# A change to a kernel

A Trainium2 kernel in raw Bass. Each change is traced through the code before it is run; then its result is given, and at the end why.

## The inputs

From the reference program:

~~~python
kernel_name = 'mk_early_fusion_d1_tok_img1024_r4_4797b3'
~~~

The reference program's inputs, by name, type and shape:

~~~text
x: float32 [16, 3, 96, 96]
txt: float32 [16, 128, 256]
L0_tok_W_lin: float32 [256, 768]
L0_tok_b_lin: float32 [256]
L0_tok_class_token: float32 [1, 1, 256]
L0_tok_position_embeddings: float32 [1, 37, 256]
L0_attn_Wq: float32 [256, 256]
L0_attn_Wk: float32 [256, 64]
L0_attn_Wv: float32 [256, 64]
L0_attn_Wo: float32 [256, 256]
L0_ffn_w1: float32 [1024, 256]
L0_ffn_conv_w: float32 [1024, 1, 3]
L0_ffn_conv_b: float32 [1024]
L0_ffn_w2: float32 [256, 1024]
~~~

## The kernel

This version passes the check below. Parts that the changes do not touch are left out, as marked.

~~~python
import numpy as np
from contextlib import ExitStack
import concourse.bass as bass
from concourse import mybir
F32 = mybir.dt.float32
BF16 = mybir.dt.bfloat16
F32R = mybir.dt.float32r
U16 = mybir.dt.uint16
ALU = mybir.AluOpType
ACT = mybir.ActivationFunctionType
AX = mybir.AxisListType
B = 16
CH, IMG, PATCH = 3, 96, 16
GRID = IMG // PATCH
NPATCH = GRID * GRID
TXT = 128
SEQ = 1 + NPATCH + TXT
D = 256
HQ, HKV, HD = 16, 4, 16
REP = HQ // HKV
HALF_WINDOW = 32
HID = 1024
LN_EPS = 1e-5
QMAX = 127.0
CLIP_MIN = 1e-5
PAIRS = B // 2
T = 2 * SEQ
NT = 3
TT = T // NT
KD = D // 128
MH = HID // 128
QB = 30
NB = T // QB
QP = REP * QB
KW = QB + 2 * HALF_WINDOW
SLOTS = 4
GROUPS = [range(g, min(g + SLOTS, NB)) for g in range(0, NB, SLOTS)]
VSTRIDE = 2 * HD
QK = HKV * HD
QGROUPS = REP + 1
KROWS = 2 * CH * PATCH
HALFP = PATCH // 2
NTOK = B * NPATCH
TOKT = -(-NTOK // 128)
LAST_TOK = NTOK - 128 * (TOKT - 1)
MAGIC = 12582912.0
NEG = -1e30
def key_start(j):
    return min(max(QB * j - HALF_WINDOW, 0), T - KW)
C_ID = 0
C_SEL = C_ID + 128
C_ROPE = C_SEL + HKV
C_KVM = C_ROPE + NT * 2 * HD
C_ONE = C_KVM + HKV
C_END = C_ONE + 128
STEP = 12
EMBED, NORM1 = 0, 1
TURN_XN, PROJECT_QK, ROPE = 2, 3, 3
TURN_Q = (5, 6, 7, 8, 9, 9)
PROJECT_V = (8, 10)
V_SPLIT = 8
SCORES = 10
TURN_P, CONTEXT = SCORES + 1, SCORES + 2
CTX_END = [CONTEXT + js[-1] for js in GROUPS]
PICK = [t + 1 for t in CTX_END]
TURN_INV = [t + 2 for t in PICK[:-1]] + [PICK[-1] + 1]
PROJECT_OUT = TURN_INV[-1] + 1
NORM2 = PROJECT_OUT + NT
TURN_XQ = NORM2 + 3
UP = TURN_XQ + 1
TURN_Y, SILU = UP + 2, UP + 3
SCALES2 = SILU + MH
DOWN = SCALES2 + 1
class Counts:
    def __init__(self, eng, n, loads=1):
        self.eng, self.n, self.per_load, self.known, self.older = eng, n, 16 * loads, {}, None
    def value(self, factor, less=0):
# ... lines 78 to 86 left out
    def pair(self):
        return self.value(1)
    @property
    def dma(self):
        return self.value(16)
    @property
    def loads(self):
        return self.value(self.per_load)
    def block(self, j):
        return self.value(NB, NB - 1 - j)
    def quarter(self, q):
        return self.value(MH // 2, MH // 2 - 1 - q)
    def tile(self, m):
        return self.value(MH, MH - 1 - m)
def in_flight(eng, pairs, loads=1):
    ages = [None if n is None else Counts(eng, n, loads) for n in pairs]
    for young, old in zip(ages, ages[1:]):
        if young is not None:
            young.older = old
    return ages
def due(ages, slot, start, count=1):
    times = [(n, slot + STEP * age - start) for age, n in enumerate(ages) if n is not None]
    return [(n, k) for n, k in times if 0 <= k < count]
def run_pairs(eng, step, loads=1):
    step(in_flight(eng, [1], loads))
    step(in_flight(eng, [2, 1], loads))
    step(in_flight(eng, [3, 2, 1], loads))
    with eng.Fori(1, PAIRS - 2) as i:
        step(in_flight(eng, [i + 3, i + 2, i + 1, i], loads))
    step(in_flight(eng, [None, PAIRS, PAIRS - 1, PAIRS - 2], loads))
    step(in_flight(eng, [None, None, PAIRS, PAIRS - 1], loads))
    step(in_flight(eng, [None, None, None, PAIRS], loads))
def constants():
    c = np.zeros((128, C_END), np.float32)
# ... lines 121 to 143 left out
def build(nc, x, txt, w_lin, b_lin, cls, pos, wq, wk, wv, wo, w1, conv_w, conv_b, w2, consts, maskbits, out):
    with ExitStack() as ctx:
        def sb(name, shape, dt=F32):
            return ctx.enter_context(nc.sbuf_tensor(name, shape, dt))
        def sem(name):
            return ctx.enter_context(nc.semaphore(name))
        def sems(name, n):
            return [sem(f"{name}{k}") for k in range(n)]
        tok_dram = nc.dram_tensor("tok_scratch", (NTOK, D), F32, kind="Internal").ap()
# ... lines 153 to 158 left out
        mask_sb = sb("mask_sb", [QP, NB * KW], U16)
        mask_v = mask_sb[:, :].bitcast(BF16).rearrange("p (j k) -> p j k", j=NB)
        identb = sb("identb", [128, 128], BF16)
# ... lines 162 to 166 left out
        w1T = sb("w1T", [128, KD, HID], BF16)
        w2T = sb("w2T", [128, MH, D], BF16)
# ... lines 169 to 185 left out
        w1q, at = carve(early, at, 128, [MH, D], BF16)
        w2q, at = carve(early, at, 128, [2, HID], BF16)
        wlin, at = carve(early, at, 128, [2, CH * PATCH * PATCH])
        wlT, at = carve(early, at, KROWS, [HALFP, D])
        tokp, at = carve(early, at, 128, [TOKT, D])
# ... lines 191 to 193 left out
        img = shared[0:KROWS, :]
# ... lines 195 to 243 left out
        osb, at = carve(shared, at, TT, [NT, D])
        am2 = sb("am2", [TT, 5, NT])
        gmax = sb("gmax", [TT, MH // 2, NT])
        gqT = sb("gqT", [128, 2, MH * TT], BF16)
        banks = [ctx.enter_context(nc.psum_tensor(f"bank{k}", [128, 512], F32)) for k in range(8)]
        S_BANK, PT_BANK, C_BANK, N_BANK, F_BANK, Z_BANK, YT_BANK, G_BANK = banks
        LAST_Q = 2 * NT - 1
        consts_in, maskbits_in, wts_in, wo_in, w12_in, wlin_in, img_in, cls_in, tok_out = (sem(s) for s in (
            "consts_in", "maskbits_in", "wts_in", "wo_in", "w12_in", "wlin_in", "img_in", "cls_in", "tok_out"))
        zeroed = sem("zeroed")
        identb_made = sem("identb_made")
        wl_turned, wl_kept = sem("wl_turned"), sem("wl_kept")
        tok_summed, tok_kept = sem("tok_summed"), sem("tok_kept")
        w_absed, w_sumall, w_scaled, w_ternary, w_turned, w_kept = (sem(s) for s in (
            "w_absed", "w_sumall", "w_scaled", "w_ternary", "w_turned", "w_kept"))
        setup_chain = sem("setup_chain")
        hin_loaded, embedded = sem("hin_loaded"), sem("embedded")
        h0_young_in, h0_in, h1_old_in = sem("h0_young_in"), sem("h0_in"), sem("h1_old_in")
        stats1, aggr1, var1, rstd1, xn_made = sem("stats1"), sem("aggr1"), sem("var1"), sem("rstd1"), sem("xn_made")
        mean_rstd1, neg_mean1 = sem("mean_rstd1"), sem("neg_mean1")
        xnT_turned, xnT_kept = sems("xnT_turned", KD), sems("xnT_kept", KD)
        qk_done, qk_kept, q_split = sems("qk_done", NT), sems("qk_kept", NT), sems("q_split", NT)
        rope_parts, roped, q_high = (sems(s, NT) for s in ("rope_parts", "roped", "q_high"))
        v_done, v_kept = sems("v_done", 2), sems("v_kept", 2)
# ... lines 268 to 271 left out
        NG = len(GROUPS)
        ctx_done, ctx_kept = sems("ctx_done", NG), sems("ctx_kept", NG)
        sums_picked, sums_inv, inv_spread, inv_turned, ctx_normed = (sems(s, NG) for s in (
            "sums_picked", "sums_inv", "inv_spread", "inv_turned", "ctx_normed"))
        wo_done, h1_made = sems("wo_done", NT), sems("h1_made", NT)
        stats2, aggr2, var2, rstd2, xn2_made = sem("stats2"), sem("aggr2"), sem("var2"), sem("rstd2"), sem("xn2_made")
        max1, clip1, inv1, scale1, diag_made = sem("max1"), sem("clip1"), sem("inv1"), sem("scale1"), sem("diag_made")
        x_rounded, xq_made = sem("x_rounded"), sem("xq_made")
        xqT_turned, xqT_kept, sT_done, sT_kept = sem("xqT_turned"), sem("xqT_kept"), sem("sT_done"), sem("sT_kept")
        up_done, dequanted, mid_tap, left_tap, conv_done, y_turned, tanhed, silued = (sem(s) for s in (
            "up_done", "dequanted", "mid_tap", "left_tap", "conv_done", "y_turned", "tanhed", "silued"))
        two_maxed, max2, clip2, inv2, scale2 = sem("two_maxed"), sem("max2"), sem("clip2"), sem("inv2"), sem("scale2")
        g_rounded, gq_made = sems("g_rounded", NT), sems("gq_made", NT)
        gqT_turned, gqT_kept, down_done = sems("gqT_turned", NT), sems("gqT_kept", NT), sems("down_done", NT)
        ffn_added, undo2 = sems("ffn_added", NT), sem("undo2")
        stored = sem("stored")
        LOADS_PER_PAIR = 6
        WEIGHT_LOADS = KD * REP + 4
        out_v = out.rearrange("(n b) s d -> n (b s) d", b=2).rearrange("n (t p) d -> n p t d", t=NT)
        txt_v = txt.rearrange("(n b) s d -> n b s d", b=2)
        tok_v = tok_dram.rearrange("(n b s) d -> n b s d", b=2, s=NPATCH)
        first2 = SEQ - TT
        txt0 = 1 + NPATCH
        n00 = TT - txt0
        n10 = TT - first2 - txt0
        def wait_apart(eng, semaphore, value):
            eng.wait_ge(zeroed, 1)
            eng.wait_ge(semaphore, value)
        block = ctx.enter_context(nc.Block())
        @block.sync
        def _(sp):
            sp.dma_start(wlin[:, :, :], w_lin.rearrange("(t p) f -> p t f", p=128)).then_inc(wlin_in, 16)
            sp.dma_start(cst[:, :], consts).then_inc(consts_in, 16)
            xv = x.rearrange("b c (hp py) w -> c py b hp w", py=PATCH)
            for c in range(CH):
                for half in range(2):
                    r0 = 2 * c * PATCH + half
                    o0 = HALFP * (1 - half)
                    dst = img[r0:r0 + 2 * PATCH - 1:2, o0:o0 + B * GRID * IMG].rearrange("p (b h w) -> p b h w", b=B, h=GRID)
                    for hp_row in range(GRID):
                        sp.dma_start(dst[:, :, hp_row, :], xv[c][:, :, hp_row, :]).then_inc(img_in, 16)
            sp.dma_start(blin[:, :], b_lin.unsqueeze(0).to_broadcast([128, D])).then_inc(cls_in, 16)
            sp.wait_ge(zeroed, 1)
            sp.dma_start(base[0:1 + NPATCH, 0, :], pos[0, :, :]).then_inc(cls_in, 16)
            sp.dma_start(base[first2:first2 + 1 + NPATCH, 1, :], pos[0, :, :]).then_inc(cls_in, 16)
            sp.dma_start(hin[0:1, 0, :], cls[0, :, :]).then_inc(cls_in, 16)
            sp.dma_start(hin[first2:first2 + 1, 1, :], cls[0, :, :]).then_inc(cls_in, 16)
            for kv in range(HKV):
                sp.dma_start(wo_sb[VSTRIDE * kv:VSTRIDE * kv + HD, :, :],
                             wo[kv * REP * HD:(kv + 1) * REP * HD, :].rearrange("(r h) d -> h r d", r=REP)
                             ).then_inc(wo_in, 16)
            sp.sem_inc(stored, 16)
            def load(i):
                parts = [
                    (hin[txt0:TT, 0, :], txt_v[i, 0, 0:n00, :]),
                    (hin[0:first2, 1, :], txt_v[i, 0, n00:TXT, :]),
                    (hin[first2 + txt0:TT, 1, :], txt_v[i, 1, 0:n10, :]),
                    (hin[0:TT, 2, :], txt_v[i, 1, n10:TXT, :]),
                    (hin[1:txt0, 0, :], tok_v[i, 0, :, :]),
                    (hin[first2 + 1:first2 + txt0, 1, :], tok_v[i, 1, :, :]),
                ]
                for dst, src in parts:
                    sp.dma_start(dst, src).then_inc(hin_loaded, 16)
            sp.wait_ge(tok_out, 16 * 2)
            load(0)
            def step(ages, nxt):
                young, att, ffn, leaving = (ages + [None] * 3)[:4]
                if nxt is not None:
                    sp.wait_ge(embedded, young.pair)
                    load(nxt)
                if att is not None:
                    if ffn is not None:
                        sp.wait_ge(h1_made[NT - 1], ffn.pair)
                    sp.wait_ge(h0_young_in, att.dma)
                    sp.dma_start(h0[:, :, :], h0_young[:, :, :]).then_inc(h0_in, 16)
                if young is not None:
                    sp.wait_ge(embedded, young.pair)
                    if att is not None:
                        sp.wait_ge(h0_in, att.dma)
                    sp.dma_start(h0_young[:, :, :], emb[:, :, :]).then_inc(h0_young_in, 16)
                if ffn is not None:
                    sp.wait_ge(h1_made[NT - 1], ffn.pair)
                    if leaving is not None:
                        sp.wait_ge(ffn_added[NT - 1], leaving.pair)
                    sp.dma_start(h1_old[:, :, :], h1[:, :, :]).then_inc(h1_old_in, 16)
                if leaving is not None:
                    sp.wait_ge(ffn_added[NT - 1], leaving.pair)
                    sp.dma_start(out_v[leaving.pair - 1], osb[:, :, :]).then_inc(stored, 16)
# ... lines 360 to 363 left out
            for n in range(PAIRS - 3, PAIRS + 1):
                step(in_flight(sp, [n + 3 - k if n + 3 - k <= PAIRS else None for k in range(4)]), None)
            sp.wait_ge(stored, 16 * (PAIRS + 1))
        @block.gpsimd
        def _(pool):
# ... lines 369 to 371 left out
            nc.gpsimd.memset(hp[:, :, :, :], 0.0)
            nc.gpsimd.memset(half_neg[:, :], -0.5).then_inc(zeroed, 1)
            pool.dma_start(w1n[:, :, :], w1.rearrange("(m p) d -> p m d", p=128)).then_inc(w12_in, 16)
            pool.dma_start(w2n[:, :, :], w2.rearrange("(t p) h -> p t h", p=128)).then_inc(w12_in, 16)
            pool.wait_ge(zeroed, 2)
            nc.gpsimd.memset(vw[:, :, :, HD:HD + 1], 1.0).then_inc(zeroed, 1)
            pool.dma_start(mask_sb[:, :], maskbits).then_inc(maskbits_in, 16)
            wq_v = wq.rearrange("(k p) (kv r h) -> k r p kv h", p=128, r=REP, h=HD)
            for k in range(KD):
                for r in range(REP):
                    pool.dma_start(wqk[:, k, r * HKV * HD:(r + 1) * HKV * HD].rearrange("p (kv h) -> p kv h", h=HD),
                                   wq_v[k, r]).then_inc(wts_in, 16)
            pool.dma_start(wqk[:, :, HQ * HD:], wk.rearrange("(k p) n -> p k n", p=128)).then_inc(wts_in, 16)
            pool.dma_start(wv_sb[:, :, :], wv.rearrange("(k p) n -> p k n", p=128)).then_inc(wts_in, 16)
            pool.dma_start(cw[:, :, :], conv_w.rearrange("(m p) o k -> p m (o k)", p=128)).then_inc(wts_in, 16)
            pool.dma_start(cb[:, :], conv_b.rearrange("(m p) -> p m", p=128), allow_slow_non_contiguous=True).then_inc(wts_in, 16)
            pool.wait_ge(tok_kept, TOKT)
            full = 128 * (TOKT - 1)
            pool.dma_start(tok_dram[0:full, :].rearrange("(t p) d -> p t d", p=128),
                           tokp[:, 0:TOKT - 1, :]).then_inc(tok_out, 16)
            pool.dma_start(tok_dram[full:NTOK, :], tokp[0:LAST_TOK, TOKT - 1, :]).then_inc(tok_out, 16)
            pool.wait_ge(cls_in, 16 * 5)
            def embed(n):
                pool.wait_ge(hin_loaded, n.loads)
                if n.older is not None:
                    pool.wait_ge(h0_young_in, n.older.dma)
                nc.gpsimd.tensor_tensor(emb[:, :, :], hin[:, :, :], base[:, :, :], ALU.add).then_inc(embedded, 1)
            def rstd(n, var, ve, rs, done):
                pool.wait_ge(var, n.pair)
                nc.gpsimd.tensor_tensor(rs[:, :], ve[:, :], half_neg[:, :], ALU.pow).then_inc(done, 1)
# ... lines 402 to 451 left out
            def spread_inv(n, k):
                cnt = len(GROUPS[k])
                pool.wait_ge(sums_inv[k], n.pair)
                nc.gpsimd.tensor_tensor(
# ... lines 456 to 458 left out
                    ALU.mult).then_inc(inv_spread[k], 1)
            def step(ages):
                for s in range(STEP):
                    for n, _ in due(ages, s, EMBED):
                        embed(n)
                        rstd(n, var1, ve1, rs1, rstd1)
                    for n, _ in due(ages, s, NORM2):
                        rstd(n, var2, ve2, rs2, rstd2)
                    for n, _ in due(ages, s, NORM1):
                        norm1(n)
                    for k in range(NG):
                        for n, _ in due(ages, s, PICK[k]):
                            spread_inv(n, k)
                    for n, _ in due(ages, s, NORM2 + 1):
                        quant_x(n)
                    for n, t in due(ages, s, SCALES2, NT):
                        quant_g(n, t)
                    for n, t in due(ages, s, ROPE, NT):
                        rope(n, t)
            run_pairs(pool, step, LOADS_PER_PAIR)
        @block.scalar
        def _(act):
            for s in range(4):
                act.wait_ge(wl_turned, s + 1)
                dt, px = s // 2, 4 * (s % 2)
                nc.scalar.copy(wlT[:, px:px + 4, dt * 128:(dt + 1) * 128],
                               banks[s][0:KROWS, :].rearrange("p (x d) -> p x d", x=4)).then_inc(wl_kept, 1)
            for s in range(4):
                act.wait_ge(w_turned, s + 1)
                src = banks[4 + s][:, :].bitcast(BF16)
                if s < 2:
                    dst = w1T[:, s, :]
                else:
                    t = s - 2
                    dst = w2T[:, :, t * 128:(t + 1) * 128]
                    src = src.rearrange("p (m d) -> p m d", m=MH)
                nc.scalar.copy(dst, src).then_inc(w_kept, 1)
            act.wait_ge(wts_in, 16 * WEIGHT_LOADS)
            act.wait_ge(zeroed, 3)
            def keep_xnT(n, k):
                act.wait_ge(xnT_turned[k], n.pair)
                nc.scalar.copy(xnT[:, k, :], F_BANK[:, 0:T]).then_inc(xnT_kept[k], 1)
            def keep_qk(n, t):
                act.wait_ge(qk_done[t], n.pair)
                nc.scalar.copy(qk[:, t, :], F_BANK[0:TT, 0:QGROUPS * QK]).then_inc(qk_kept[t], 1)
            def keep_v(n, part):
                j0, j1 = ((0, V_SPLIT), (V_SPLIT, NB))[part]
                act.wait_ge(v_done[part], n.pair)
                nc.scalar.copy(vw[:, j0:j1, :, 0:HD],
                               F_BANK[0:KW, 0:(j1 - j0) * QK].rearrange("p (j k h) -> p j k h", k=HKV, h=HD)
                               ).then_inc(v_kept[part], 1)
            def keep_q(n, load):
                t, dst = load // 2, (q_hl, q_lh)[load % 2]
                act.wait_ge(qT_turned[load], n.pair)
                nc.scalar.copy(dst[:, t * TT:(t + 1) * TT, :].bitcast(F32R),
                               (S_BANK if load == LAST_Q else F_BANK)[:, 0:REP * TT].rearrange("p (r c) -> p c r", r=REP)
                               ).then_inc(qT_kept[load], 1)
            def keep_k(n):
                act.wait_ge(kT_turned, n.pair)
                for kv in range(HKV):
                    o = nc.scalar.activation(kbd[:, kv, :].bitcast(F32R), F_BANK[:, 0:T], ACT.Copy,
                                             scale=kvmask[:, kv:kv + 1])
                o.then_inc(kbd_kept, 1)
            def keep_mid(n):
                act.wait_ge(sT_done, n.pair)
                nc.scalar.copy(sT[:, :], YT_BANK[:, 0:T]).then_inc(sT_kept, 1)
                act.wait_ge(xqT_turned, n.pair)
                nc.scalar.copy(xqT[:, :, :],
                               Z_BANK[:, :].bitcast(BF16)[:, 0:KD * T].rearrange("p (k c) -> p k c", k=KD)
                               ).then_inc(xqT_kept, 1)
            def mid(n, m):
                act.wait_ge(dequanted, n.tile(m))
                nc.scalar.activation(u[:, m % 4, :].rearrange("p (b s) -> p b s", b=2), hp[:, m % 4, :, 1:SEQ + 1],
                                     ACT.Identity, bias=cb[:, m:m + 1], scale=cw[:, m, 1:2]).then_inc(mid_tap, 1)
            def tanh(n, m):
                act.wait_ge(y_turned, n.tile(m))
                if m >= 2:
                    act.wait_ge(silued, n.tile(m - 2))
                nc.scalar.activation(th[:, m % 2, :], YT_BANK[0:TT, 0:NT * 128], ACT.Tanh,
                                     scale=0.5).then_inc(tanhed, 1)
            def exp(n, j):
                act.wait_ge(shifted, n.block(j))
                if j >= 3:
                    act.wait_ge(p_turned, n.block(j - 3))
                nc.scalar.activation(pr[:, j % 3, :], sm[:, j % 3, :], ACT.Exp,
                                     scale=HD ** -0.5).then_inc(exped, 1)
            def keep_pT(n, j):
                act.wait_ge(p_turned, n.block(j))
                nc.scalar.copy(pT[:, j % 3, :], PT_BANK[0:KW, 0:HKV * QP]).then_inc(pT_kept, 1)
            def keep_ctx(n, k):
                js = GROUPS[k]
                act.wait_ge(ctx_done[k], n.pair)
                nc.scalar.copy(ctxT[:, js[0] * QB:(js[-1] + 1) * QB, :],
                               C_BANK[:, 0:len(js) * QP].rearrange("p (q r) -> p q r", r=REP)).then_inc(ctx_kept[k], 1)
            def keep_gqT(n, t):
                act.wait_ge(gqT_turned[t], n.pair)
                if t == 2:
                    act.wait_ge(down_done[0], n.pair)
                nc.scalar.copy(gqT[:, t % 2, :], G_BANK[:, :].bitcast(BF16)[:, 0:MH * TT]).then_inc(gqT_kept[t], 1)
            def step(ages):
                for s in range(STEP):
                    for n, j in due(ages, s, SCORES + 1, NB):
                        exp(n, j)
                    for n, m in due(ages, s, TURN_Y, MH):
                        tanh(n, m)
                    for n, _ in due(ages, s, TURN_XN):
                        keep_xnT(n, 0)
                    for n, t in due(ages, s, PROJECT_QK, 2):
                        keep_qk(n, 2 * t)
                    for load in range(2 * NT):
                        for n, _ in due(ages, s, TURN_Q[load]):
                            keep_q(n, load)
                    for n, _ in due(ages, s, TURN_Q[LAST_Q]):
                        keep_k(n)
                    for n, m in due(ages, s, UP, MH):
                        mid(n, m)
                    for n, j in due(ages, s, TURN_P, NB):
                        keep_pT(n, j)
                    for n, _ in due(ages, s, TURN_XN):
                        keep_xnT(n, 1)
                    for n, _ in due(ages, s, PROJECT_QK):
                        keep_qk(n, 1)
                    for n, t in due(ages, s, DOWN, NT):
                        keep_gqT(n, t)
                    for part in range(2):
                        for n, _ in due(ages, s, PROJECT_V[part]):
                            keep_v(n, part)
                    for n, _ in due(ages, s, TURN_XQ):
                        keep_mid(n)
                    for k in range(NG):
                        for n, _ in due(ages, s, CTX_END[k]):
                            keep_ctx(n, k)
            run_pairs(act, step)
        @block.vector
        def _(dve):
            link_count = [0]
            def link(o):
                link_count[0] += 1
                o.then_inc(setup_chain, 1)
                dve.wait_ge(setup_chain, link_count[0])
            dve.wait_ge(consts_in, 16)
            nc.vector.tensor_copy(identb[:, :], ident).then_inc(identb_made, 1)
            dve.wait_ge(w12_in, 32)
            nc.vector.tensor_reduce(wabs[:, 0:1], w1n[:, :, :], axis=AX.XY, op=ALU.add, apply_absolute_value=True)
            nc.vector.tensor_reduce(wabs[:, 1:2], w2n[:, :, :], axis=AX.XY, op=ALU.add,
                                    apply_absolute_value=True).then_inc(w_absed, 1)
            dve.wait_ge(w_sumall, 1)
            link(nc.vector.tensor_scalar(wstat[:, 0:2], banks[7][:, 0:2], 1.0 / (HID * D), CLIP_MIN,
                                         ALU.mult, ALU.max))
            nc.vector.tensor_scalar(w1s[:, :], wstat[:, 0:1], 1.0 / QMAX, None, ALU.mult)
            nc.vector.tensor_scalar(w2s[:, :], wstat[:, 1:2], 0.5 / QMAX, None, ALU.mult)
            link(nc.vector.reciprocal(wstat[:, 2:4], wstat[:, 0:2]))
            for n, (w, q) in enumerate(((w1n, w1q), (w2n, w2q))):
                link(nc.vector.tensor_scalar(w[:, :, :], w[:, :, :], wstat[:, 2 + n:3 + n], MAGIC, ALU.mult, ALU.add))
                link(nc.vector.tensor_scalar(w[:, :, :], w[:, :, :], MAGIC, 1.0, ALU.subtract, ALU.min))
                nc.vector.tensor_scalar(q[:, :, :], w[:, :, :], -1.0, None, ALU.max).then_inc(w_ternary, 1)
            dve.wait_ge(cls_in, 16 * 5)
            for s in range(TOKT):
                rows = 128 if s < TOKT - 1 else LAST_TOK
                dve.wait_ge(tok_summed, s + 1)
                nc.vector.tensor_tensor(tokp[0:rows, s, :], banks[s % 4][0:rows, 0:D], blin[0:rows, :],
                                        ALU.add).then_inc(tok_kept, 1)
            dve.wait_ge(zeroed, 3)
            def stats_of(n, h, st, mv, ve, stats, aggr, var):
# ... lines 623 to 651 left out
            def dequant(n, m):
                dve.wait_ge(up_done, n.tile(m))
                if m == 0:
                    dve.wait_ge(sT_kept, n.pair)
                nc.vector.tensor_tensor(hp[:, m % 4, :, 1:SEQ + 1],
                                        Z_BANK[:, 0:T].rearrange("p (b s) -> p b s", b=2),
                                        sT[:, :].rearrange("p (b s) -> p b s", b=2), ALU.mult).then_inc(dequanted, 1)
            def tap(n, m, side, after, done):
                dve.wait_ge(after, n.tile(m))
                u_v = u[:, m % 4, :].rearrange("p (b s) -> p b s", b=2)
                nc.vector.scalar_tensor_tensor(out=u_v, in0=hp[:, m % 4, :, side:side + SEQ],
                                               scalar=cw[:, m, side:side + 1], in1=u_v,
                                               op0=ALU.mult, op1=ALU.add).then_inc(done, 1)
            def silu(n, m):
                dve.wait_ge(tanhed, n.tile(m))
# ... lines 667 to 672 left out
            def two_tiles_max(n, q):
                dve.wait_ge(silued, n.tile(2 * q + 1))
                nc.vector.tensor_reduce(gmax[:, q, :], g[:, :, 256 * q:256 * (q + 1)], axis=AX.X, op=ALU.max,
                                        apply_absolute_value=True).then_inc(two_maxed, 1)
            def scales2(n):
                dve.wait_ge(two_maxed, n.quarter(MH // 2 - 1))
                nc.vector.tensor_reduce(am2[:, 0, :], gmax[:, :, :].rearrange("p q t -> p t q"), axis=AX.X,
                                        op=ALU.max).then_inc(max2, 1)
# ... lines 681 to 687 left out
            def row_max(n, j):
                dve.wait_ge(scored, n.block(j))
                nc.vector.tensor_reduce(mx[:, j % 4, :],
                                        S_BANK[0:QP, 0:HKV * KW].rearrange("p (k c) -> p k c", k=HKV),
                                        axis=AX.X, op=ALU.max).then_inc(maxed, 1)
# ... lines 693 to 700 left out
            def invert_sums(n, k):
                cnt = len(GROUPS[k]) * HKV
                dve.wait_ge(sums_picked[k], n.pair)
                nc.vector.reciprocal(rcp[:, k % 2, 0:cnt], N_BANK[0:QP, 0:cnt]).then_inc(sums_inv[k], 1)
            def norm_ctx(n, k):
                js = GROUPS[k]
# ... lines 707 to 711 left out
            def stats1_of(n):
                dve.wait_ge(embedded, n.pair)
                stats_of(n, emb, st1, mv1, ve1, stats1, aggr1, var1)
            def stats2_of(n):
                for t in range(NT):
                    dve.wait_ge(h1_made[t], n.pair)
                stats_of(n, h1, st2, mv2, ve2, stats2, aggr2, var2)
# ... lines 719 to 726 left out
            def add_ffn(n, t):
# ... lines 728 to 734 left out
                o.then_inc(ffn_added[t], 1)
            def step(ages):
                for s in range(STEP):
                    for n, m in due(ages, s, SILU, MH):
                        silu(n, m)
                    for n, j in due(ages, s, SCORES, NB):
                        row_max(n, j)
                    for n, m in due(ages, s, UP, MH):
                        dequant(n, m)
                    for n, j in due(ages, s, SCORES, NB):
                        shift(n, j)
                    for n, _ in due(ages, s, EMBED):
                        stats1_of(n)
                    for k in range(NG):
                        for n, _ in due(ages, s, PICK[k]):
                            invert_sums(n, k)
                    for n, _ in due(ages, s, NORM2):
                        stats2_of(n)
                    for n, _ in due(ages, s, NORM2 + 1):
                        scales1(n)
                    for n, m in due(ages, s, UP + 1, MH):
                        tap(n, m, 0, mid_tap, left_tap)
                    for n, m in due(ages, s, UP + 1, MH):
                        tap(n, m, 2, left_tap, conv_done)
                    for n, _ in due(ages, s, NORM2):
                        norm2(n)
                    for n, t in due(ages, s, DOWN + 1, NT):
                        add_ffn(n, t)
                    for n, t in due(ages, s, PROJECT_OUT, NT):
                        add_att(n, t)
                    for n, m in due(ages, s, SILU, MH):
                        if m % 2:
                            two_tiles_max(n, m // 2)
                    for n, _ in due(ages, s, SCALES2 - 1):
                        scales2(n)
                    for k in range(NG):
                        for n, _ in due(ages, s, TURN_INV[k]):
                            norm_ctx(n, k)
            run_pairs(dve, step)
        @block.tensor
        def _(pe):
            pe.wait_ge(consts_in, 16)
            pe.wait_ge(wlin_in, 16)
            for s in range(4):
                dt, px0 = s // 2, 4 * (s % 2)
                for n in range(4):
                    o = nc.tensor.transpose(banks[s][0:KROWS, n * 128:(n + 1) * 128], wlin[:, dt, px0 + n::HALFP], ident)
                o.then_inc(wl_turned, 1)
            pe.wait_ge(w_absed, 1)
            nc.tensor.matmul(banks[7][:, 0:2], ones, wabs[:, :], start=True, stop=True).then_inc(w_sumall, 1)
            pe.wait_ge(wl_kept, 4)
            pe.wait_ge(img_in, 16 * 2 * CH * GRID)
            for s in range(TOKT):
                rows = 128 if s < TOKT - 1 else LAST_TOK
                if s >= 4:
                    pe.wait_ge(tok_kept, s - 3)
                for px in range(HALFP):
                    at = HALFP + px + s * 128 * PATCH
                    o = nc.tensor.matmul(banks[s % 4][0:rows, 0:D],
                                         img[:, at:at + PATCH * (rows - 1) + 1:PATCH],
                                         wlT[:, px, :], start=(px == 0), stop=(px == HALFP - 1))
                o.then_inc(tok_summed, 1)
            pe.wait_ge(identb_made, 1)
            for s in range(4):
                pe.wait_ge(w_ternary, 1 if s < 2 else 2)
                dst = banks[4 + s][:, :].bitcast(BF16)
                for m in range(MH):
                    src = w1q[:, m, s * 128:(s + 1) * 128] if s < 2 else w2q[:, s - 2, m * 128:(m + 1) * 128]
                    o = nc.tensor.transpose(dst[:, m * 128:(m + 1) * 128], src, identb[:, :])
                o.then_inc(w_turned, 1)
            pe.wait_ge(w_kept, 4)
            pe.wait_ge(tok_kept, TOKT)
            pe.wait_ge(wts_in, 16 * WEIGHT_LOADS)
            pe.wait_ge(wo_in, 16 * HKV)
            pe.wait_ge(maskbits_in, 16)
            pe.wait_ge(zeroed, 3)
            def turn_xn(n, k):
                if k == 0:
                    pe.wait_ge(xn_made, n.pair)
                    if n.older is not None:
                        pe.wait_ge(v_kept[1], n.older.pair)
                else:
                    pe.wait_ge(xnT_kept[k - 1], n.pair)
                for t in range(NT):
                    o = nc.tensor.transpose(F_BANK[:, t * TT:(t + 1) * TT],
                                            xn[:, t, k * 128:(k + 1) * 128], ident[0:TT, 0:TT])
                o.then_inc(xnT_turned[k], 1)
            def project_qk(n, t):
                pe.wait_ge(xnT_kept[KD - 1] if t == 0 else qk_kept[t - 1], n.pair)
                for k in range(KD):
                    o = nc.tensor.matmul(F_BANK[0:TT, 0:QGROUPS * QK], xnT[:, k, t * TT:(t + 1) * TT],
                                         wqk[:, k, :], start=(k == 0), stop=(k == KD - 1))
                o.then_inc(qk_done[t], 1)
            def project_v(n, part):
                j0, j1 = ((0, V_SPLIT), (V_SPLIT, NB))[part]
                pe.wait_ge(kbd_kept if part else qT_kept[3], n.pair)
                for j in range(j0, j1):
                    k0 = key_start(j)
                    for k in range(KD):
                        o = nc.tensor.matmul(F_BANK[0:KW, (j - j0) * QK:(j - j0 + 1) * QK],
                                             xnT[:, k, k0:k0 + KW], wv_sb[:, k, :],
                                             start=(k == 0), stop=(k == KD - 1))
                o.then_inc(v_done[part], 1)
            def turn_q(n, load):
                t, part = load // 2, load % 2
                if part == 0:
# ... lines 841 to 844 left out
                else:
                    last_user = {0: qk_kept[NT - 1], 4: v_kept[0]}
                    pe.wait_ge(last_user.get(load, qT_kept[load - 1]), n.pair)
                for r in range(REP):
                    o = nc.tensor.transpose((S_BANK if load == LAST_Q else F_BANK)[:, r * TT:(r + 1) * TT],
                                            qsp[:, t, r, part:part + 2, :].rearrange("p a c -> p (a c)"),
                                            ident[0:TT, 0:TT])
                o.then_inc(qT_turned[load], 1)
            def turn_k(n):
                pe.wait_ge(qT_kept[LAST_Q - 1], n.pair)
                for t in range(NT):
                    o = nc.tensor.transpose(F_BANK[:, t * TT:(t + 1) * TT],
                                            qsp[:, t, REP, 0:2, :].rearrange("p a c -> p (a c)"), ident[0:TT, 0:TT])
                o.then_inc(kT_turned, 1)
            def spread_scale(n):
                pe.wait_ge(diag_made, n.pair)
                if n.older is not None:
                    pe.wait_ge(silued, n.older.tile(MH - 1))
                nc.tensor.matmul(YT_BANK[:, 0:T], ones[0:TT, :], diag[:, :], start=True, stop=True).then_inc(sT_done, 1)
            def turn_xq(n):
                pe.wait_ge(xq_made, n.pair)
                dst = Z_BANK[:, :].bitcast(BF16)
                for k in range(KD):
                    for t in range(NT):
                        o = nc.tensor.transpose(dst[:, k * T + t * TT:k * T + (t + 1) * TT],
                                                xq[:, t, k * 128:(k + 1) * 128], identb[0:TT, 0:TT])
                o.then_inc(xqT_turned, 1)
            def up(n, m):
                if m == 0:
                    pe.wait_ge(xqT_kept, n.pair)
                else:
                    pe.wait_ge(dequanted, n.tile(m - 1))
# ... lines 877 to 880 left out
            def turn_y(n, m):
                pe.wait_ge(conv_done, n.tile(m))
                if m == 0:
                    pe.wait_ge(sT_kept, n.pair)
                else:
                    pe.wait_ge(silued, n.tile(m - 1))
# ... lines 887 to 903 left out
            def turn_p(n, j):
                pe.wait_ge(exped, n.block(j))
                if j:
                    pe.wait_ge(pT_kept, n.block(j - 1))
                for kv in range(HKV):
                    o = nc.tensor.transpose(PT_BANK[0:KW, kv * QP:(kv + 1) * QP],
                                            pr[:, j % 3, kv * KW:(kv + 1) * KW], ident[0:QP, 0:QP])
                o.then_inc(p_turned, 1)
# ... lines 912 to 926 left out
            def pick_row_sums(n, k):
                pe.wait_ge(ctx_kept[k], n.pair)
                if k:
                    pe.wait_ge(ctx_normed[k - 1], n.pair)
                elif n.older is not None:
                    pe.wait_ge(h1_made[NT - 1], n.older.pair)
                for c, j in enumerate(GROUPS[k]):
                    o = nc.tensor.matmul(N_BANK[0:QP, c * HKV:(c + 1) * HKV], ctxT[:, j * QB:(j + 1) * QB, :],
                                         pick_sums, start=True, stop=True)
                o.then_inc(sums_picked[k], 1)
            def turn_inv(n, k):
                pe.wait_ge(inv_spread[k], n.pair)
                for c in range(len(GROUPS[k])):
                    o = nc.tensor.transpose(N_BANK[:, c * QP:(c + 1) * QP], rx[:, k % 2, c, :], ident[0:QP, 0:QP])
                o.then_inc(inv_turned[k], 1)
            def project_out(n, t):
                pe.wait_ge(ctx_normed[NG - 1] if t == 0 else h1_made[t - 1], n.pair)
                for r in range(REP):
                    o = nc.tensor.matmul(N_BANK[0:TT, 0:D], ctxn[:, t * TT:(t + 1) * TT, r], wo_sb[:, r, :],
                                         start=(r == 0), stop=(r == REP - 1))
                o.then_inc(wo_done[t], 1)
# ... lines 948 to 956 left out
            def down(n, t):
                pe.wait_ge(gqT_kept[t], n.pair)
                for m in range(MH):
                    o = nc.tensor.matmul(G_BANK[0:TT, 0:D], gqT[:, t % 2, m * TT:(m + 1) * TT], w2T[:, m, :],
                                         start=(m == 0), stop=(m == MH - 1))
                o.then_inc(down_done[t], 1)
            def step(ages):
                for s in range(STEP):
                    for n, j in due(ages, s, SCORES, NB):
                        scores(n, j)
                    for n, m in due(ages, s, UP, MH):
                        up(n, m)
                    for n, m in due(ages, s, TURN_Y, MH):
                        turn_y(n, m)
                    for n, _ in due(ages, s, TURN_XN):
                        turn_xn(n, 0)
                    for n, t in due(ages, s, PROJECT_QK, 2):
                        project_qk(n, 2 * t)
                    for load in range(2 * NT):
                        for n, _ in due(ages, s, TURN_Q[load]):
                            turn_q(n, load)
                    for n, t in due(ages, s, DOWN + 1, NT):
                        down(n, t)
                    for n, _ in due(ages, s, TURN_Q[LAST_Q]):
                        turn_k(n)
                    for k in range(NG):
                        for n, _ in due(ages, s, TURN_INV[k]):
                            turn_inv(n, k)
                        for n, _ in due(ages, s, PICK[k]):
                            pick_row_sums(n, k)
                    for n, t in due(ages, s, PROJECT_OUT, NT):
                        project_out(n, t)
                    for n, j in due(ages, s, TURN_P, NB):
                        turn_p(n, j)
                    for n, j in due(ages, s, CONTEXT, NB):
                        context(n, j)
                    for n, _ in due(ages, s, TURN_XN):
                        turn_xn(n, 1)
                    for n, _ in due(ages, s, PROJECT_QK):
                        project_qk(n, 1)
                    for n, t in due(ages, s, DOWN, NT):
                        turn_gq(n, t)
                    for part in range(2):
                        for n, _ in due(ages, s, PROJECT_V[part]):
                            project_v(n, part)
                    for n, _ in due(ages, s, TURN_XQ):
                        spread_scale(n)
                        turn_xq(n)
            run_pairs(pe, step)
_INS = ['x', 'txt', 'L0_tok_W_lin', 'L0_tok_b_lin', 'L0_tok_class_token', 'L0_tok_position_embeddings',
        'L0_attn_Wq', 'L0_attn_Wk', 'L0_attn_Wv', 'L0_attn_Wo', 'L0_ffn_w1', 'L0_ffn_conv_w', 'L0_ffn_conv_b',
        'L0_ffn_w2']
def kernel(**inputs):
    import numpy as _np
    import concourse.bacc as _bacc
# ... lines 1012 to 1016 left out
    for name, a in [(n, inputs[n]) for n in _INS] + [("consts", table), ("masks", masks)]:
        a = _np.ascontiguousarray(a)
        arrays[f"in_{name}"] = a
        args.append(nc.dram_tensor(f"in_{name}", a.shape, _mybir.dt.from_np(a.dtype), kind="ExternalInput").ap())
    out = nc.dram_tensor("out", (B, SEQ, D), F32, kind="ExternalOutput").ap()
# ... lines 1022 to 1025 left out
~~~

## The check

Each version is built for the chip and then run in the instruction-level simulator with its race detector on. The run must end, and the outputs must be finite and agree with the reference within bounds. A version can fail by a data race, a semaphore race, a deadlock, NaN or inf, wrong values, a read of memory that it has not written, or a refusal by the build. The simulator fills memory that was never written with NaN and refuses most reads of bytes that still belong to an earlier tile.

## Change 1, to the kernel above

~~~diff
--- before.py
+++ after.py
@@ -107,8 +107,10 @@
 def due(ages, slot, start, count=1):
     times = [(n, slot + STEP * age - start) for age, n in enumerate(ages) if n is not None]
     return [(n, k) for n, k in times if 0 <= k < count]
-def run_pairs(eng, step, loads=1):
+def run_pairs(eng, step, loads=1, after_first=None):
     step(in_flight(eng, [1], loads))
+    if after_first is not None:
+        after_first()
     step(in_flight(eng, [2, 1], loads))
     step(in_flight(eng, [3, 2, 1], loads))
     with eng.Fori(1, PAIRS - 2) as i:
@@ -247,9 +249,11 @@
         gqT = sb("gqT", [128, 2, MH * TT], BF16)
         banks = [ctx.enter_context(nc.psum_tensor(f"bank{k}", [128, 512], F32)) for k in range(8)]
         S_BANK, PT_BANK, C_BANK, N_BANK, F_BANK, Z_BANK, YT_BANK, G_BANK = banks
+        W_BANKS = [N_BANK, Z_BANK, YT_BANK, G_BANK]
         LAST_Q = 2 * NT - 1
-        consts_in, maskbits_in, wts_in, wo_in, w12_in, wlin_in, img_in, cls_in, tok_out = (sem(s) for s in (
-            "consts_in", "maskbits_in", "wts_in", "wo_in", "w12_in", "wlin_in", "img_in", "cls_in", "tok_out"))
+        consts_in, wts_in, w12_in, wlin_in, cls_in, tok_out = (sem(s) for s in (
+            "consts_in", "wts_in", "w12_in", "wlin_in", "cls_in", "tok_out"))
+        img_in = sems("img_in", CH)
         zeroed = sem("zeroed")
         identb_made = sem("identb_made")
         wl_turned, wl_kept = sem("wl_turned"), sem("wl_kept")
@@ -286,7 +290,8 @@
         ffn_added, undo2 = sems("ffn_added", NT), sem("undo2")
         stored = sem("stored")
         LOADS_PER_PAIR = 6
-        WEIGHT_LOADS = KD * REP + 4
+        CLS_LOADS = 5 + HKV
+        WEIGHT_LOADS = KD * REP + 5
         out_v = out.rearrange("(n b) s d -> n (b s) d", b=2).rearrange("n (t p) d -> n p t d", t=NT)
         txt_v = txt.rearrange("(n b) s d -> n b s d", b=2)
         tok_v = tok_dram.rearrange("(n b s) d -> n b s d", b=2, s=NPATCH)
@@ -297,6 +302,9 @@
         def wait_apart(eng, semaphore, value):
             eng.wait_ge(zeroed, 1)
             eng.wait_ge(semaphore, value)
+        def img_rows(c, half):
+            r0 = 2 * c * PATCH + half
+            return img[r0:r0 + 2 * PATCH - 1:2, :]
         block = ctx.enter_context(nc.Block())
         @block.sync
         def _(sp):
@@ -304,12 +312,13 @@
             sp.dma_start(cst[:, :], consts).then_inc(consts_in, 16)
             xv = x.rearrange("b c (hp py) w -> c py b hp w", py=PATCH)
             for c in range(CH):
-                for half in range(2):
-                    r0 = 2 * c * PATCH + half
-                    o0 = HALFP * (1 - half)
-                    dst = img[r0:r0 + 2 * PATCH - 1:2, o0:o0 + B * GRID * IMG].rearrange("p (b h w) -> p b h w", b=B, h=GRID)
-                    for hp_row in range(GRID):
-                        sp.dma_start(dst[:, :, hp_row, :], xv[c][:, :, hp_row, :]).then_inc(img_in, 16)
+                dst = img_rows(c, 0)[:, HALFP:HALFP + B * GRID * IMG].rearrange("p (b h w) -> p b h w", b=B, h=GRID)
+                for hp_row in range(GRID):
+                    sp.dma_start(dst[:, :, hp_row, :], xv[c][:, :, hp_row, :]).then_inc(img_in[c], 16)
+            for c in range(CH):
+                sp.wait_ge(img_in[c], 16 * GRID)
+                sp.dma_start(img_rows(c, 1)[:, 0:B * GRID * IMG],
+                             img_rows(c, 0)[:, HALFP:HALFP + B * GRID * IMG]).then_inc(img_in[c], 16)
             sp.dma_start(blin[:, :], b_lin.unsqueeze(0).to_broadcast([128, D])).then_inc(cls_in, 16)
             sp.wait_ge(zeroed, 1)
             sp.dma_start(base[0:1 + NPATCH, 0, :], pos[0, :, :]).then_inc(cls_in, 16)
@@ -319,7 +328,7 @@
             for kv in range(HKV):
                 sp.dma_start(wo_sb[VSTRIDE * kv:VSTRIDE * kv + HD, :, :],
                              wo[kv * REP * HD:(kv + 1) * REP * HD, :].rearrange("(r h) d -> h r d", r=REP)
-                             ).then_inc(wo_in, 16)
+                             ).then_inc(cls_in, 16)
             sp.sem_inc(stored, 16)
             def load(i):
                 parts = [
@@ -332,8 +341,9 @@
                 ]
                 for dst, src in parts:
                     sp.dma_start(dst, src).then_inc(hin_loaded, 16)
-            sp.wait_ge(tok_out, 16 * 2)
+            sp.wait_ge(tok_out, 16)
             load(0)
+            sp.wait_ge(tok_out, 16 * 3)
             def step(ages, nxt):
                 young, att, ffn, leaving = (ages + [None] * 3)[:4]
                 if nxt is not None:
@@ -375,7 +385,7 @@
             pool.dma_start(w2n[:, :, :], w2.rearrange("(t p) h -> p t h", p=128)).then_inc(w12_in, 16)
             pool.wait_ge(zeroed, 2)
             nc.gpsimd.memset(vw[:, :, :, HD:HD + 1], 1.0).then_inc(zeroed, 1)
-            pool.dma_start(mask_sb[:, :], maskbits).then_inc(maskbits_in, 16)
+            pool.dma_start(mask_sb[:, :], maskbits).then_inc(wts_in, 16)
             wq_v = wq.rearrange("(k p) (kv r h) -> k r p kv h", p=128, r=REP, h=HD)
             for k in range(KD):
                 for r in range(REP):
@@ -385,12 +395,14 @@
             pool.dma_start(wv_sb[:, :, :], wv.rearrange("(k p) n -> p k n", p=128)).then_inc(wts_in, 16)
             pool.dma_start(cw[:, :, :], conv_w.rearrange("(m p) o k -> p m (o k)", p=128)).then_inc(wts_in, 16)
             pool.dma_start(cb[:, :], conv_b.rearrange("(m p) -> p m", p=128), allow_slow_non_contiguous=True).then_inc(wts_in, 16)
+            full = 128 * (TOKT - 1)
+            pool.wait_ge(tok_kept, 1)
+            pool.dma_start(tok_dram[0:128, :], tokp[:, 0, :]).then_inc(tok_out, 16)
             pool.wait_ge(tok_kept, TOKT)
-            full = 128 * (TOKT - 1)
-            pool.dma_start(tok_dram[0:full, :].rearrange("(t p) d -> p t d", p=128),
-                           tokp[:, 0:TOKT - 1, :]).then_inc(tok_out, 16)
+            pool.dma_start(tok_dram[128:full, :].rearrange("(t p) d -> p t d", p=128),
+                           tokp[:, 1:TOKT - 1, :]).then_inc(tok_out, 16)
             pool.dma_start(tok_dram[full:NTOK, :], tokp[0:LAST_TOK, TOKT - 1, :]).then_inc(tok_out, 16)
-            pool.wait_ge(cls_in, 16 * 5)
+            pool.wait_ge(cls_in, 16 * CLS_LOADS)
             def embed(n):
                 pool.wait_ge(hin_loaded, n.loads)
                 if n.older is not None:
@@ -483,16 +495,6 @@
                 dt, px = s // 2, 4 * (s % 2)
                 nc.scalar.copy(wlT[:, px:px + 4, dt * 128:(dt + 1) * 128],
                                banks[s][0:KROWS, :].rearrange("p (x d) -> p x d", x=4)).then_inc(wl_kept, 1)
-            for s in range(4):
-                act.wait_ge(w_turned, s + 1)
-                src = banks[4 + s][:, :].bitcast(BF16)
-                if s < 2:
-                    dst = w1T[:, s, :]
-                else:
-                    t = s - 2
-                    dst = w2T[:, :, t * 128:(t + 1) * 128]
-                    src = src.rearrange("p (m d) -> p m d", m=MH)
-                nc.scalar.copy(dst, src).then_inc(w_kept, 1)
             act.wait_ge(wts_in, 16 * WEIGHT_LOADS)
             act.wait_ge(zeroed, 3)
             def keep_xnT(n, k):
@@ -555,6 +557,17 @@
                 if t == 2:
                     act.wait_ge(down_done[0], n.pair)
                 nc.scalar.copy(gqT[:, t % 2, :], G_BANK[:, :].bitcast(BF16)[:, 0:MH * TT]).then_inc(gqT_kept[t], 1)
+            def keep_ternary():
+                for s in range(4):
+                    act.wait_ge(w_turned, s + 1)
+                    src = W_BANKS[s][:, :].bitcast(BF16)
+                    if s < 2:
+                        dst = w1T[:, s, :]
+                    else:
+                        t = s - 2
+                        dst = w2T[:, :, t * 128:(t + 1) * 128]
+                        src = src.rearrange("p (m d) -> p m d", m=MH)
+                    nc.scalar.copy(dst, src).then_inc(w_kept, 1)
             def step(ages):
                 for s in range(STEP):
                     for n, j in due(ages, s, SCORES + 1, NB):
@@ -588,7 +601,7 @@
                     for k in range(NG):
                         for n, _ in due(ages, s, CTX_END[k]):
                             keep_ctx(n, k)
-            run_pairs(act, step)
+            run_pairs(act, step, after_first=keep_ternary)
         @block.vector
         def _(dve):
             link_count = [0]
@@ -612,7 +625,7 @@
                 link(nc.vector.tensor_scalar(w[:, :, :], w[:, :, :], wstat[:, 2 + n:3 + n], MAGIC, ALU.mult, ALU.add))
                 link(nc.vector.tensor_scalar(w[:, :, :], w[:, :, :], MAGIC, 1.0, ALU.subtract, ALU.min))
                 nc.vector.tensor_scalar(q[:, :, :], w[:, :, :], -1.0, None, ALU.max).then_inc(w_ternary, 1)
-            dve.wait_ge(cls_in, 16 * 5)
+            dve.wait_ge(cls_in, 16 * CLS_LOADS)
             for s in range(TOKT):
                 rows = 128 if s < TOKT - 1 else LAST_TOK
                 dve.wait_ge(tok_summed, s + 1)
@@ -783,7 +796,8 @@
             pe.wait_ge(w_absed, 1)
             nc.tensor.matmul(banks[7][:, 0:2], ones, wabs[:, :], start=True, stop=True).then_inc(w_sumall, 1)
             pe.wait_ge(wl_kept, 4)
-            pe.wait_ge(img_in, 16 * 2 * CH * GRID)
+            for c in range(CH):
+                pe.wait_ge(img_in[c], 16 * (GRID + 1))
             for s in range(TOKT):
                 rows = 128 if s < TOKT - 1 else LAST_TOK
                 if s >= 4:
@@ -794,20 +808,20 @@
                                          img[:, at:at + PATCH * (rows - 1) + 1:PATCH],
                                          wlT[:, px, :], start=(px == 0), stop=(px == HALFP - 1))
                 o.then_inc(tok_summed, 1)
-            pe.wait_ge(identb_made, 1)
-            for s in range(4):
-                pe.wait_ge(w_ternary, 1 if s < 2 else 2)
-                dst = banks[4 + s][:, :].bitcast(BF16)
-                for m in range(MH):
-                    src = w1q[:, m, s * 128:(s + 1) * 128] if s < 2 else w2q[:, s - 2, m * 128:(m + 1) * 128]
-                    o = nc.tensor.transpose(dst[:, m * 128:(m + 1) * 128], src, identb[:, :])
-                o.then_inc(w_turned, 1)
-            pe.wait_ge(w_kept, 4)
             pe.wait_ge(tok_kept, TOKT)
             pe.wait_ge(wts_in, 16 * WEIGHT_LOADS)
-            pe.wait_ge(wo_in, 16 * HKV)
-            pe.wait_ge(maskbits_in, 16)
+            pe.wait_ge(cls_in, 16 * CLS_LOADS)
             pe.wait_ge(zeroed, 3)
+            def turn_ternary():
+                pe.wait_ge(identb_made, 1)
+                for s in range(4):
+                    pe.wait_ge(w_ternary, 1 if s < 2 else 2)
+                    dst = W_BANKS[s][:, :].bitcast(BF16)
+                    for m in range(MH):
+                        src = w1q[:, m, s * 128:(s + 1) * 128] if s < 2 else w2q[:, s - 2, m * 128:(m + 1) * 128]
+                        o = nc.tensor.transpose(dst[:, m * 128:(m + 1) * 128], src, identb[:, :])
+                    o.then_inc(w_turned, 1)
+                pe.wait_ge(w_kept, 4)
             def turn_xn(n, k):
                 if k == 0:
                     pe.wait_ge(xn_made, n.pair)
@@ -984,8 +998,6 @@
                             turn_inv(n, k)
                         for n, _ in due(ages, s, PICK[k]):
                             pick_row_sums(n, k)
-                    for n, t in due(ages, s, PROJECT_OUT, NT):
-                        project_out(n, t)
                     for n, j in due(ages, s, TURN_P, NB):
                         turn_p(n, j)
                     for n, j in due(ages, s, CONTEXT, NB):
@@ -999,10 +1011,12 @@
                     for part in range(2):
                         for n, _ in due(ages, s, PROJECT_V[part]):
                             project_v(n, part)
+                    for n, t in due(ages, s, PROJECT_OUT, NT):
+                        project_out(n, t)
                     for n, _ in due(ages, s, TURN_XQ):
                         spread_scale(n)
                         turn_xq(n)
-            run_pairs(pe, step)
+            run_pairs(pe, step, after_first=turn_ternary)
 _INS = ['x', 'txt', 'L0_tok_W_lin', 'L0_tok_b_lin', 'L0_tok_class_token', 'L0_tok_position_embeddings',
         'L0_attn_Wq', 'L0_attn_Wk', 'L0_attn_Wv', 'L0_attn_Wo', 'L0_ffn_w1', 'L0_ffn_conv_w', 'L0_ffn_conv_b',
         'L0_ffn_w2']
~~~

### Trace

1. The hunks, in the diff's order.
- `run_pairs` gains `after_first`, called once between the first and second `step`.
- `W_BANKS = [N_BANK, Z_BANK, YT_BANK, G_BANK]` (banks 3, 5, 6, 7). `wo_in` and `maskbits_in` go, and `img_in` becomes three semaphores.
- `CLS_LOADS = 9` and `WEIGHT_LOADS = 13`. `img_rows(c, half)` is new.
- SP: the half-1 image rows come from an SBUF-to-SBUF copy. The `wo` loads now increment `cls_in`. `load(0)` waits for `tok_out` 16, and a wait for 48 follows it.
- Pool: the mask load increments `wts_in`. The token store is split in three on `tok_out`.
- ACT: the `w_turned` copies move into `keep_ternary`.
- DVE: the `cls_in` wait becomes 144.
- PE: new `img_in` and `cls_in` waits. The ternary transposes and the `identb_made` and `w_kept` waits move into `turn_ternary`. `project_out` moves later in each slot.

2. Constants. B=16, GRID=6, NPATCH=36, NTOK=576, TOKT=5, LAST_TOK=64, SEQ=165, T=330, TT=110, NB=11. GROUPS end at j = 3, 7, 10, so CTX_END = 15, 19, 22; PICK = 16, 20, 23; TURN_INV = 18, 22, 24; PROJECT_OUT = 25; NORM2 = 28; TURN_XQ = 31; UP = 32; DOWN = 44.

3. Image copy. Are the half-1 bytes the same as before? Formerly both halves received `xv[c]`, half 0 at column 8 and half 1 at column 0. Now `img_rows(c, 0)[:, 8:9224]` is copied to `img_rows(c, 1)[:, 0:9216]`: 16 partitions, step 2, in dim 0 on both sides, which is a form DMA already used here. The highest column PE reads is 8+7+8192+16*63 = 9215, inside 0:9216. Six loads give `img_in[c]` 96, and SP waits for 96 before issuing the copy, so every source byte has landed. The copy then takes it to 112, and PE waits `16 * (GRID + 1)` = 112. No increment beyond 96 exists before the SP wait passes, so each wait has one meaning. This closes.

4. Merged counts. `cls_in`: `blin` 1, `base` 2, `hin` 2, `wo` 4, in total 9, and every waiter asks for 144. `wts_in`: mask 1, wq 2*4 = 8, wk, wv, cw, cb 4, in total 13; ACT and PE ask for 208. Both are full totals, so the mixing of engine completions cannot satisfy them early. The mask and `wo_sb` are covered for PE by these waits.

5. `identb`. The `identb_made` wait now follows step 1. Could an identb read in `scores` at slot 10 (partly left out) come too early? DVE writes `identb` before the two reductions, the second of which carries `w_absed`, and PE waits `w_absed` before anything else of that kind and later `tok_kept` 5. The Trainium skill's TensorE page gives VectorE as strict FIFO, so the copy precedes those increments. Closed.

6. W_BANKS during step 1. Slots 0..11 of pair 1 use F (turns, projections), S (the last `turn_q`, scores) and PT (`turn_p` slot 11). N is first used at slot 16, Z and YT at 31, G at 44. Setup used N for `tok_summed` with s=3 and `wl_turned` with s=3; PE waits `wl_kept` 4 and `tok_kept` 5 before the loop. G held `w_sumall`; its DVE read precedes `w_ternary` 2, awaited before s=3. ACT copies bank s while PE transposes into bank s+1, which is a different bank. `w_kept` 4 closes PE's return to these banks.

7. Deadlock through `after_first`. PE waits `w_kept` 4 after issuing all of its step 1. ACT reaches `keep_ternary` after its step 1, whose waits at slots 0..11 (`xnT_turned`, `qk_done`, `qT_turned`, `kT_turned`, `v_done`, `shifted` for j=0, `p_turned` for j=0) come from PE and DVE step 1, which Pool's step 1 feeds. The printed waits show no need for PE's second step. `w1T` and `w2T` are first read at slots 32 and 45, after `w_kept`. No cycle appears.

8. `w1q` and `w2q` live in `early` and are now read after step 1. Whether a step-1 tile shares `early` lies in lines left out, so nothing is concluded from it.

9. `project_out` moved. It runs at slots 25, 26, 27 (s = 1, 2, 3), now behind `turn_p`, `context`, `turn_xn(1)`, `project_qk(1)`, `turn_gq` and `project_v`. Could one of those need `h1_made` of the same slot? `turn_xn(1)` needs `xnT_kept[0]`, `project_qk(1)` needs `qk_kept[0]`, both from ACT with no `wo_done` before them. `pick_row_sums(k=0)` of the younger pair, s=4, needs the older `h1_made[2]`, s=3. DVE's `add_att` precedes only `two_tiles_max`, `scales2` and `norm_ctx` in its slot. The order holds, with `context` partly unseen.

10. Token stores. Pool now runs:
`pool.wait_ge(tok_kept, 1)`; store of rows 0:128, `tok_out` +16 (A);
`pool.wait_ge(tok_kept, TOKT)`; store of rows 128:512, +16 (B); store of rows 512:576, +16 (C).
SP runs `sp.wait_ge(tok_out, 16)`, then `load(0)`, which reads rows 0:36 and 36:72 of `tok_dram`. Those rows come from A only, so DRAM ranges of B and C do not overlap the read.

11. Does `tok_out` >= 16 mean that A has landed? Between A and B, Pool waits only for `tok_kept` 5, which DVE supplies from PE sums. Nothing on that path depends on A's completion, and Pool does not wait on `tok_out` before it issues B or C. So A, B and C can be in flight together on one semaphore.

12. Does being on one Pool queue order them? The Trainium skill's DMA page says no: up to 16 engines finish independently, each posting +1, and two DMAs in flight on one semaphore can fill an earlier count with the later one's increments. For example, 12 increments of A plus 4 of B reach 16 while four engines' shares of A are outstanding. SP then issues `load(0)` and may read rows of `tok_dram` not yet written.

13. Contrast with the other waits. The later `sp.wait_ge(tok_out, 16 * 3)` is the full total and sound, but it comes after `load(0)` and cannot protect it. The old `tok_out` 32 was also full. `img_in[c]` at 96 is intermediate but no seventh DMA is issued before it passes. Only the `tok_out` 16 wait is intermediate with later increments free to arrive.

14. Weighing. Counts, banks, the image copy and the reordering hold on the printed lines; the `early` overlap cannot be judged. The fault of steps 10 to 12 is met in setup, ahead of the loop: the wait for 16 can be met by increments from different stores. The unordered read of `tok_dram` is its consequence. In most timings A finishes long before B, so values would probably be right, but a race detector should report the ambiguous wait. The forecast is a semaphore race on `tok_out`; the main doubt is whether same-queue DMA increments are treated as ordered.

Verdict before the run: it fails with a semaphore race (chance of passing: 24 in 100).

### Result

The version failed with a semaphore race.

~~~text
SemaphoreRace: Pool (I-250) increments semaphore 105:tok_out from 16 to 32 and is not ordered after SP (I-90)'s wait for it >= 16, which can be met by Pool (I-248) (incremented it to 16) and also by this update: on hardware the wait may pass after either.
~~~

## Trying a fix

Steps 10 to 12 found this fault. Pool I-248 is the store of rows 0:128, I-250 the store of rows 128:512, and SP I-90 the wait for 16. The second increment needs an order after the first; a Pool wait for `tok_out` 16 supplies it without another semaphore.

~~~diff
--- before.py
+++ after.py
@@ -400,4 +400,5 @@
             pool.dma_start(tok_dram[0:128, :], tokp[:, 0, :]).then_inc(tok_out, 16)
             pool.wait_ge(tok_kept, TOKT)
+            pool.wait_ge(tok_out, 16)
             pool.dma_start(tok_dram[128:full, :].rearrange("(t p) d -> p t d", p=128),
                            tokp[:, 1:TOKT - 1, :]).then_inc(tok_out, 16)
~~~

At Pool's new wait only the first store can have raised `tok_out`, so 16 means that it landed; both later stores are ordered after the increments that SP counts. The total stays 48, and no cycle arises because the first store needs only `tok_kept` 1. The remaining risk is a hidden data race: later stores still read `tokp` while the first step runs, the ternary transposes read `w1q` and `w2q` after PE's first step, and the layout of `early` is left out. Chance of passing: 77 in 100.

The patched version passed the check.

The run confirms that Pool's wait cures the fault; the patched version was not run on a chip. It gives up the overlap of the first store with the issue of the next two, while `load(0)` stays early. "The first store needs only `tok_kept` 1" is false: `pool.wait_ge(zeroed, 2)` also precedes it; neither needs `load(0)`. The risk named in `early` rested on left-out lines, and no race showed there.

## Why change 1 failed

The deciding rule is that, where a wait counts a DMA's increment, an increment which it did not count must be ordered after that wait, or after the increments that it counted; the second store's was ordered after neither. The Trainium skill's DMA page gives the reason, since the engines finish independently. Before the change, `sp.wait_ge(tok_out, 16 * 2)` stood before `load(0)` and asked for the full total.

By that page a chip could be harmed too: `load(0)` reads `tok_dram` rows 0:72, which may not have landed. How often that would happen was not run.

The trace in hindsight. The forecast was right, and steps 11 and 12 decided it.

Step 13 is false in "Only the `tok_out` 16 wait is intermediate with later increments free to arrive". `pool.wait_ge(tok_kept, 1)` is also intermediate, and DVE goes on to 5 without waiting for Pool. Those are in-order increments of one compute engine, not independent DMA completions.

Step 8 left the `early` overlap open, and steps 5, 7 and 9 rest partly on unseen lines. The patched version leaves all of these as the change made them and passed, which speaks for them in the simulator only. The message settles step 14's doubt about stores on one queue: their increments are not treated as ordered. Its "In most timings" was a guess. The trace named no second fault, and the run showed none.

To carry over. When one DMA is split so that a reader can start after its first part, check whether later DMAs on the same semaphore can be issued before that first part has completed and before the reader's partial wait has passed. If they can, a multiple of 16 below the full total does not identify the first part.
